# A change to a kernel

A Trainium2 kernel in Tile. Each change is traced through the code before it is run; then its result is given, and at the end why.

## The inputs

From the reference program:

~~~python
kernel_name = 'mk_conv_preact_d4_conv_nhwc192_a2f46e'
~~~

The reference program's inputs, by name, type and shape:

~~~text
x: float32 [8, 56, 56, 192]
L0_conv_p_w: float32 [576, 192]
L0_conv_p_b: float32 [576]
L0_conv_q_w: float32 [576, 192]
L0_conv_q_b: float32 [576]
L0_conv_v_w: float32 [576, 192]
L0_conv_v_b: float32 [576]
L0_conv_o_w: float32 [192, 576]
L0_conv_o_b: float32 [192]
L0_conv_slope: float32 [1, 576]
L0_conv_t1_w0: float32 [32, 1]
L0_conv_t1_b0: float32 [32]
L0_conv_t1_ws: float32 [3, 32, 32]
L0_conv_t1_bs: float32 [3, 32]
L0_conv_t1_wo: float32 [576, 32]
L0_conv_t1_bo: float32 [576]
L0_conv_t2_w0: float32 [32, 1]
L0_conv_t2_b0: float32 [32]
L0_conv_t2_ws: float32 [3, 32, 32]
L0_conv_t2_bs: float32 [3, 32]
L0_conv_t2_wo: float32 [576, 32]
L0_conv_t2_bo: float32 [576]
L1_conv_Wv: float32 [192, 192]
L1_conv_Wa: float32 [192, 486]
L1_conv_ba: float32 [486]
L1_conv_Wp: float32 [192, 192]
L1_conv_bp: float32 [192]
L2_conv_W_uv: float32 [192, 896]
L2_conv_b_uv: float32 [896]
L2_conv_gq_g: float32 [128]
L2_conv_gq_b: float32 [128]
L2_conv_gk_g: float32 [128]
L2_conv_gk_b: float32 [128]
L2_conv_lq_g: float32 [128]
L2_conv_lq_b: float32 [128]
L2_conv_lk_g: float32 [128]
L2_conv_lk_b: float32 [128]
L2_conv_rel_bias: float32 [225]
L2_conv_W_proj: float32 [384, 192]
L2_conv_b_proj: float32 [192]
L3_conv_A: float32 [192, 192]
L3_conv_Bv: float32 [192]
L3_conv_Cv: float32 [192]
L3_conv_Dv: float32 [192]
L3_conv_res_scale: float32 [1]
~~~

## The kernel

This version passes the check below. Parts that the changes do not touch are left out, as marked.

~~~python
from contextlib import ExitStack
import numpy as np
import concourse.bass as bass
import concourse.tile as tile
from concourse import mybir
F32 = mybir.dt.float32
AF = mybir.ActivationFunctionType
ALU = mybir.AluOpType
AX = mybir.AxisListType
PSUM = bass.MemoryType.PSUM
DRAM = bass.MemoryType.DRAM
C = 192
CP = 96
H = 56
HW = H * H
EPS = 1e-5
class Ctx:
    def __init__(self, tc):
        self.tc, self.nc, self.n = tc, tc.nc, 0
    def tile(self, pool, shape, tag, bufs=None):
        self.n += 1
        kw = {} if bufs is None else {"bufs": bufs}
        return pool.tile(list(shape), F32, tag=tag, name=f"{tag}_{self.n}", **kw)
def dma_queue(nc, i):
    return (nc.sync, nc.scalar)[i % 2]
class GroupNorm:
    def __init__(self, cx, es, gmat):
        self.cx = cx
        nc = cx.nc
        pool = es.enter_context(cx.tc.tile_pool(name="gn_c", bufs=1))
        self.g = cx.tile(pool, [CP, CP], "gmat")
        nc.sync.dma_start(self.g, gmat)
        self.eps = cx.tile(pool, [CP, 1], "eps")
        nc.vector.memset(self.eps, EPS)
        self.small = es.enter_context(cx.tc.tile_pool(name="gn_s", bufs=2))
    def __call__(self, xt, psum, tag="gn"):
        cx, nc = self.cx, self.cx.nc
        rstd = cx.tile(self.small, [CP, 2], "rstd")
        nbias = cx.tile(self.small, [CP, 2], "nbias")
        st = cx.tile(self.small, [CP, 2, 7, 6], "st")
        mv = cx.tile(self.small, [CP, 2, 2], "mv")
        for k in range(2):
            for j in range(7):
                nc.vector.bn_stats(st[:, k, j, :], xt[:, k, j * 448 : (j + 1) * 448])
            nc.vector.bn_aggr(mv[:, k, :], st[:, k, :, :].rearrange("p a b -> p (a b)"))
        mean = cx.tile(self.small, [CP, 2], "mean")
        nc.vector.tensor_copy(mean, mv[:, :, 0])
        gm = cx.tile(psum, [CP, 2], tag)
        nc.tensor.matmul(gm, self.g, mean, start=True, stop=True)
        gms = cx.tile(self.small, [CP, 2], "gms")
        nc.vector.tensor_copy(gms, gm)
        dev = cx.tile(self.small, [CP, 2], "dev")
        nc.vector.tensor_tensor(dev, mean, gms, ALU.subtract)
        nc.vector.tensor_tensor(dev, dev, dev, ALU.mult)
        nc.vector.tensor_tensor(dev, dev, mv[:, :, 1], ALU.add)
        gv = cx.tile(psum, [CP, 2], tag)
        nc.tensor.matmul(gv, self.g, dev, start=True, stop=True)
        sd = cx.tile(self.small, [CP, 2], "sd")
        nc.scalar.activation(sd, gv, AF.Sqrt, bias=self.eps)
        nc.vector.reciprocal(rstd, sd)
        nc.vector.scalar_tensor_tensor(nbias, gms, -1.0, rstd, ALU.mult, ALU.mult)
# ... lines 62 to 261 stand in the diff
    v[111] = 0.0
# ... lines 263 to 280 stand in the diff
            f"{t}_w0": i[f"{p}{t}_w0"].reshape(32, 1),
            f"{t}_b0": i[f"{p}{t}_b0"].reshape(32, 1),
# ... lines 283 to 289 stand in the diff
    return bass.AP(ap.tensor, ap.offset, [list(ap.ap[0]), *(list(d) for d in dims)])
def layer1(cx, xin, xout, w, consts):
    tc, nc = cx.tc, cx.nc
    B = len(xin)
    HD, KK, HEADS = 32, 9, 6
    N = 28
    NX = 14
    NG = 8
    NT, NR = 7, 4
    TW = NR * N
    NP = NX * KK
    W1 = H + 1
    HK = HEADS * KK
    scale = 0.25 * HD ** (-0.5)
    with ExitStack() as es:
        gn = GroupNorm(cx, es, consts["gmat"])
        cp = es.enter_context(tc.tile_pool(name="l1c", bufs=1))
        dp = es.enter_context(tc.tile_pool(name="l1d", bufs=3, space=DRAM))
        wv = cx.tile(cp, [CP, 2, C], "wv")
        nc.sync.dma_start(wv, w["Wv"].rearrange("(k p) c -> p k c", p=CP))
        wa = cx.tile(cp, [CP + 1, 2, KK * HK], "wa")
        nc.scalar.dma_start(wa[0:CP], w["Wa"].rearrange("(k p) c -> p k c", p=CP))
        nc.scalar.dma_start(wa[CP : CP + 1, 0], w["ba"])
        wp = cx.tile(cp, [CP, 2, C], "wp")
        nc.sync.dma_start(wp, w["Wp"].rearrange("(k p) c -> p k c", p=CP))
        bp = cx.tile(cp, [CP, 2], "bp")
        nc.scalar.dma_start(bp, w["bp"])
        xcs = [cx.tile(cp, [CP, 2, 2 * NR, N, KK], f"xc{i}") for i in range(2)]
        for xc in xcs:
            nc.vector.memset(xc[:, :, :, 0, :], 0.0)
        pools = [cx.tile(cp, [CP + 1, 2, 2 * NR, N], f"pool{i}") for i in range(2)]
        for pool4 in pools:
            nc.vector.memset(pool4[CP : CP + 1, 0], 4.0)
        bds = [cx.tile(cp, [NP, NG, NX, HK], f"bd{i}") for i in range(2)]
        for bd in bds:
            nc.gpsimd.memset(bd, 0.0)
        xp = es.enter_context(tc.tile_pool(name="l1x", bufs=2))
        wk = es.enter_context(tc.tile_pool(name="l1w", bufs=2))
        ps = es.enter_context(tc.tile_pool(name="l1p", bufs=2, space=PSUM))
        def load(b):
            xt = cx.tile(xp, [CP, 2, HW], "xt")
            for k in range(2):
                nc.sync.dma_start(xt[:, k], xin[b][:, k])
            return xt
        def patches(c):
            b, t0, nt, _ = chunks[c]
            xc, pool4 = xcs[c % 2], pools[c % 2]
            xt, (rstd, nbias) = xts[b], norms[b]
            y0, ny = NR * t0, NR * nt
            if t0 == 0:
                nc.gpsimd.memset(xc[:, :, 0, :, 0:3], 0.0)
            for k in range(2):
                s, o = rstd[:, k : k + 1], nbias[:, k : k + 1]
                v = xt[:, k].rearrange("p (y x) -> p y x", x=H)
                for q in range(KK):
                    i, j = divmod(q, 3)
# ... lines 346 to 348 left out
                    src = v[:, row : row + 2 * (ny - ry) - 1 : 2, x0 : x0 + 2 * (N - rx) - 1 : 2]
                    dst = xc[:, k, ry:ny, rx:, q]
                    if k == 0:
                        nc.scalar.activation(dst, src, AF.Identity, bias=o, scale=s)
                    else:
                        affine(nc.vector, dst, src, s, o)
                acc = pool4[0:CP, k, 0:ny]
                p = [xc[:, k, 0:ny, :, q] for q in (4, 5, 7, 8)]
                nc.gpsimd.tensor_tensor(acc, p[0], p[1], ALU.add)
                nc.gpsimd.tensor_tensor(acc, acc, p[2], ALU.add)
                nc.gpsimd.tensor_tensor(acc, acc, p[3], ALU.add)
        def attention(n):
            c, r0 = place[n]
            pool4 = pools[c % 2]
            pa = cx.tile(ps, [TW, HK, KK], "b")
            for k in range(2):
                nk = CP + 1 - k
                nc.tensor.matmul(
                    pa,
                    pool4[0:nk, k, r0 : r0 + NR, :],
                    wa[0:nk, k, :],
# ... lines 370 to 372 left out
            shape = [TW, HK, KK]
            top = cx.tile(wk, [TW, HK], "top")
            nc.vector.tensor_reduce(top, pa, AX.X, ALU.max)
            at = cx.tile(wk, shape, "at")
            nc.vector.tensor_tensor(at, pa, top.unsqueeze(2).to_broadcast(shape), ALU.subtract)
            nc.scalar.activation(at, at, AF.Exp, scale=scale)
            den = cx.tile(wk, [TW, HK], "den")
            nc.vector.tensor_reduce(den, at, AX.X, ALU.add)
            nc.vector.reciprocal(den, den)
            aq = cx.tile(wk, [TW, KK, HK], "aq")
            nc.vector.tensor_tensor(
                aq.rearrange("n q f -> n f q"), at, den.unsqueeze(2).to_broadcast(shape), ALU.mult
            )
            ad = cx.tile(dp, [TW, KK, HK], "ad")
            nc.sync.dma_start(ad, aq)
            return ad
        def spread(n, ad):
            bd = bds[n % 2]
            av = ad.rearrange("(g x) q f -> x q g f", x=NX)
            for x in range(NX):
                nc.sync.dma_start(bd[x * KK : (x + 1) * KK, :, x, :], av[x])
        def values(n):
            c, r0 = place[n]
            xc = xcs[c % 2]
            v = cx.tile(wk, [NP, NG, C], "v")
            for r in range(NR):
                pv = cx.tile(ps, [NP, 2, C], "v")
                for u in range(2):
                    for k in range(2):
                        nc.tensor.matmul(
                            pv[:, u, :],
                            xc[:, k, r0 + r, u * NX : (u + 1) * NX, :],
# ... lines 405 to 408 left out
                nc.scalar.copy(v[:, 2 * r : 2 * r + 2, :], pv)
            return v
        def attend(n, v, before):
            bd = bds[n % 2]
            now = [cx.tile(ps, [CP, 8, W1], f"y{c}") for c in range(2)]
            for g in range(NG):
                r, half = divmod(g, 2)
                x0 = N * half
                parts = []
                if r:
                    parts.append((now, 2 * r - 1, 0, 3))
                else:
                    parts.append((now, 0, 1, 2))
                    if before is not None:
                        parts.append((before, 7, 0, 1))
                for banks, row, i0, ni in parts:
                    for c in range(2):
                        for j0, nj in ((0, 2), (2, 1)):
                            for u in range(3):
                                h = 3 * c + u
                                rows = slice(u * HD, (u + 1) * HD)
                                nc.tensor.matmul(
                                    sub(banks[c][rows, row, x0 + j0 :], (2, NX), (W1, ni), (1, nj)),
                                    v[:, g, h * HD : (h + 1) * HD],
                                    sub(bd[:, g, 0, h * KK + 3 * i0 + j0 :], (HK, NX), (3, ni), (1, nj)),
                                    start=(g == 0 and banks is now and j0 == 0),
                                    stop=True,
                                    skip_group_check=True,
                                )
            return now
        def fold(xt, t, banks):
            ys = cx.tile(wk, [CP, 2, 8, H], "ys")
            for c in range(2):
                nc.scalar.copy(ys[:, c], banks[c][:, :, 1:])
            for m in range(2):
                pf = cx.tile(ps, [CP, 8 * H], "b")
                for k in range(2):
                    nc.tensor.matmul(
                        pf, wp[:, k, m * CP : (m + 1) * CP], ys[:, k], start=(k == 0), stop=(k == 1)
                    )
                xv = xt[:, m, t * 8 * H : (t + 1) * 8 * H]
                nc.vector.scalar_tensor_tensor(xv, pf, bp[:, m : m + 1], xv, ALU.add, ALU.add)
        def store(b, xt):
# ... lines 452 to 467 left out
        banks = None
        for n, (b, t) in enumerate(strips):
# ... lines 470 to 483 left out
            banks = now
# ... lines 485 to 497 left out
def layer2(cx, xin, xout, w, consts):
    tc, nc = cx.tc, cx.nc
    B = len(xin)
    E, S, WT = 384, 128, 64
    NCH = (HW + 127) // 128
    UNITS = [(4 * u, min(4, NCH - 4 * u)) for u in range((NCH + 3) // 4)]
    with ExitStack() as es:
        gn = GroupNorm(cx, es, consts["gmat"])
        cp = es.enter_context(tc.tile_pool(name="l2c", bufs=1))
        dp = es.enter_context(tc.tile_pool(name="l2d", bufs=1, space=DRAM))
# ... lines 508 to 510 left out
        def load(pool, b):
            xt = cx.tile(pool, [CP, 2, HW], "xt")
            for k in range(2):
                nc.sync.dma_start(xt[:, k], xin[b][:, k])
            return xt
        def normalize(b, xt, xw):
            for k in range(2):
                s, o = norms[:, b, 0, k : k + 1], norms[:, b, 1, k : k + 1]
                for r in range(7):
                    src = xt[:, k, r * 448 : (r + 1) * 448].rearrange("p (i v j) -> p v i j", i=8, j=8)
                    dst = xw[0:CP, k, r * 448 : (r + 1) * 448].rearrange("p (v i j) -> p v i j", i=8, j=8)
                    if r % 2:
                        nc.scalar.activation(dst, src, AF.Identity, bias=o, scale=s)
                    else:
                        affine(nc.vector, dst, src, s, o)
        with ExitStack() as ps1:
            c1 = ps1.enter_context(tc.tile_pool(name="l2c1", bufs=1))
            xp = ps1.enter_context(tc.tile_pool(name="l2x1", bufs=2))
            wk = ps1.enter_context(tc.tile_pool(name="l2w1", bufs=3))
            psa = ps1.enter_context(tc.tile_pool(name="l2a1", bufs=3, space=PSUM))
            psk = ps1.enter_context(tc.tile_pool(name="l2k1", bufs=1, space=PSUM))
# ... lines 532 to 602 left out
        c2 = es.enter_context(tc.tile_pool(name="l2c2", bufs=1))
        psb = es.enter_context(tc.tile_pool(name="l2b", bufs=8, space=PSUM))
# ... lines 605 to 614 left out
        bias = cx.tile(c2, [128, WT], "bias")
# ... lines 616 to 624 left out
        tables = []
        with tc.tile_pool(name="l2t", bufs=1) as tp:
# ... lines 627 to 643 left out
        xp = es.enter_context(tc.tile_pool(name="l2x", bufs=2))
        wp = es.enter_context(tc.tile_pool(name="l2xw", bufs=1))
        wk = es.enter_context(tc.tile_pool(name="l2w", bufs=2))
        n_unit = 0
        xt = load(xp, 0)
# ... lines 649 to 777 left out
def layer3(cx, xin, xout, w, consts):
    tc, nc = cx.tc, cx.nc
    B = len(xin)
    G = 2 if B % 2 == 0 else 1
    NS = G * H + G
    with ExitStack() as es:
        gn = GroupNorm(cx, es, consts["gmat"])
        cp = es.enter_context(tc.tile_pool(name="l3c", bufs=1))
# ... lines 786 to 793 left out
        bv, cv = vec[:, 0, :], vec[:, 1, :]
        xp = es.enter_context(tc.tile_pool(name="l3x", bufs=2))
        hp = es.enter_context(tc.tile_pool(name="l3h", bufs=1))
        wk = es.enter_context(tc.tile_pool(name="l3w", bufs=2))
        psc = es.enter_context(tc.tile_pool(name="l3p", bufs=3, space=PSUM))
        psg = es.enter_context(tc.tile_pool(name="l3g", bufs=2, space=PSUM))
        def load(g):
            xt = cx.tile(xp, [CP, 2, G, HW], "xt")
            for i in range(G):
                for k in range(2):
                    nc.sync.dma_start(xt[:, k, i], xin[g * G + i][:, k])
            return xt
# ... lines 806 to 829 left out
        def step(h, t):
            ps = cx.tile(psc, [CP, 2, NS], "h")
            for m in range(2):
                for k in range(2):
                    nc.tensor.matmul(
                        ps[:, m, :],
                        am[:, k, m * CP : (m + 1) * CP],
                        h[:, k, t - 1, :],
                        start=(k == 0),
                        stop=(k == 1),
                    )
            nc.vector.tensor_tensor(h[:, :, t, :], ps, h[:, :, t, :], ALU.add)
# ... lines 842 to 857 left out
        xt = load(0)
        for g in range(B // G):
            nxt = load(g + 1) if g + 1 < B // G else None
            hh = cx.tile(hp, [CP, 2, H, NS], "hh")
# ... lines 862 to 877 left out
    cx = Ctx(tc)
    B = d["x"].shape[0]
    with ExitStack() as es:
        dp = es.enter_context(tc.tile_pool(name="mid", bufs=1, space=DRAM))
# ... lines 882 to 884 left out
        ims.append([out[b] for b in range(B)])
# ... lines 886 to 892 left out
    B = x.shape[0]
# ... lines 894 to 915 left out
~~~

## The check

Each version is built for the chip and then run in the instruction-level simulator with its race detector on. The run must end, and the outputs must be finite and agree with the reference within bounds. A version can fail by a data race, a semaphore race, a deadlock, NaN or inf, wrong values, a read of memory that it has not written, or a refusal by the build. The simulator fills memory that was never written with NaN and refuses most reads of bytes that still belong to an earlier tile. Tile gives a tile its slot at its first write; tiles of one tag take their slots in the order in which the code first writes them, while other ready work may be reordered; a deadlock over slots is found when the kernel is built.

## Change 1, to the kernel above

~~~diff
--- before.py
+++ after.py
@@ -62,200 +62,469 @@
         return rstd, nbias
 def affine(eng, out, in_, scale, bias):
     eng.tensor_scalar(out, in_, scale, bias, ALU.mult, ALU.add)
+CA, CB = 128, 64
+HH, HQ = H // 2, HW // 2
+def image_dma(queue, dram, xa, xb, store=False):
+    parts = [(xa[0:CP], dram[:, 0]), (xa[CP:CA], dram[0 : CA - CP, 1])]
+    for h in range(2):
+        parts.append((xb[h * CB : (h + 1) * CB], dram[CA - CP :, 1, h * HQ : (h + 1) * HQ]))
+    for s, d in parts:
+        if store:
+            queue.dma_start(d, s)
+        else:
+            queue.dma_start(s, d)
+def sub(ap, *dims):
+    return bass.AP(ap.tensor, ap.offset, [list(ap.ap[0]), *(list(d) for d in dims)])
+class GroupNormSplit:
+    def __init__(self, cx, es, gmat):
+        self.cx = cx
+        nc = cx.nc
+        pool = es.enter_context(cx.tc.tile_pool(name="gs_c", bufs=1))
+        self.g = cx.tile(pool, [128, 2, 2, 128], "gmat")
+        nc.sync.dma_start(self.g, gmat)
+        self.eps = cx.tile(pool, [128, 1], "eps")
+        nc.vector.memset(self.eps, EPS)
+        self.small = es.enter_context(cx.tc.tile_pool(name="gs_s", bufs=2))
+    def spread(self, psum, tag, v):
+        nc = self.cx.nc
+        ps = self.cx.tile(psum, [128, 2], tag)
+        for m in range(2):
+            for k in range(2):
+                nc.tensor.matmul(
+                    ps[:, m : m + 1], self.g[:, k, m, :], v[:, k : k + 1], start=(k == 0), stop=(k == 1)
+                )
+        return ps
+    def __call__(self, xa, xb, psum, tag):
+        cx, nc = self.cx, self.cx.nc
+        mv = cx.tile(self.small, [128, 2, 2], "mv")
+        for k, (x, n) in enumerate(((xa, 7), (xb, 4))):
+            st = cx.tile(self.small, [128, n, 6], f"st{k}")
+            w = x.shape[-1] // n
+            for j in range(n):
+                nc.vector.bn_stats(st[:, j, :], x[:, j * w : (j + 1) * w])
+            nc.vector.bn_aggr(mv[:, k, :], st.rearrange("p a b -> p (a b)"))
+        mean = cx.tile(self.small, [128, 2], "mean")
+        nc.vector.tensor_copy(mean, mv[:, :, 0])
+        gms = cx.tile(self.small, [128, 2], "gms")
+        nc.vector.tensor_copy(gms, self.spread(psum, tag, mean))
+        dev = cx.tile(self.small, [128, 2], "dev")
+        nc.vector.tensor_tensor(dev, mean, gms, ALU.subtract)
+        nc.vector.tensor_tensor(dev, dev, dev, ALU.mult)
+        nc.vector.tensor_tensor(dev, dev, mv[:, :, 1], ALU.add)
+        sd = cx.tile(self.small, [128, 2], "sd")
+        nc.scalar.activation(sd, self.spread(psum, tag, dev), AF.Sqrt, bias=self.eps)
+        rstd = cx.tile(self.small, [128, 2], "rstd")
+        nc.vector.reciprocal(rstd, sd)
+        nbias = cx.tile(self.small, [128, 2], "nbias")
+        nc.vector.scalar_tensor_tensor(nbias, gms, -1.0, rstd, ALU.mult, ALU.mult)
+        return rstd, nbias
 def layer0(cx, xin, xout, w, consts):
     tc, nc = cx.tc, cx.nc
     B = len(xin)
-    D1, NDC = 576, 6
+    NS, DS = 9, 64
+    NC = 5
     NP = 112
+    T2, T1 = slice(0, H), slice(64, 64 + H)
     with ExitStack() as es:
-        gn = GroupNorm(cx, es, consts["gmat"])
+        gn = GroupNormSplit(cx, es, w["gmat"])
         cp = es.enter_context(tc.tile_pool(name="l0c", bufs=1))
         dp = es.enter_context(tc.tile_pool(name="l0d", bufs=1, space=DRAM))
-        ident = cx.tile(cp, [H, H], "ident")
-        nc.sync.dma_start(ident, consts["ident"][0:H, 0:H])
-        toep = []
+        np_ = es.enter_context(tc.tile_pool(name="l0n", bufs=2))
+        tp = es.enter_context(tc.tile_pool(name="l0t", bufs=2))
+        wk = es.enter_context(tc.tile_pool(name="l0w", bufs=2))
+        ps1 = es.enter_context(tc.tile_pool(name="l0a", bufs=4, space=PSUM))
+        ps2 = es.enter_context(tc.tile_pool(name="l0b", bufs=2, space=PSUM))
+        def load_raw(b):
+            xa, xb = cx.tile(np_, [CA, HW], "xa"), cx.tile(np_, [128, HQ], "xb")
+            image_dma(nc.sync, xin[b], xa, xb)
+            return xa, xb
+        first = load_raw(0)
+        ident = cx.tile(cp, [128, 128], "ident")
+        nc.sync.dma_start(ident, consts["ident"])
+        wqv = [cx.tile(cp, [128, 9, 128], f"wqv{k}") for k in range(2)]
+        wp = [cx.tile(cp, [128, NC, 128], f"wp{k}") for k in range(2)]
+        for k in range(2):
+            nc.scalar.dma_start(wqv[k], w[f"w_qv{k}"])
+        bqv = cx.tile(cp, [128, 9], "bqv")
+        nc.scalar.dma_start(bqv, w["b_qv"])
+        eds = []
         with ExitStack() as pes:
             pp = pes.enter_context(tc.tile_pool(name="l0p", bufs=1))
-            pps = pes.enter_context(tc.tile_pool(name="l0pp", bufs=2, space=PSUM))
             rpe = cx.tile(pp, [32, NP], "rpe")
             nc.sync.dma_start(rpe, consts["rpe"])
-            sl = cx.tile(pp, [CP, NDC], "sl")
+            sl = cx.tile(pp, [DS, NS], "sl")
             nc.sync.dma_start(sl, w["slope"])
             nc.vector.tensor_scalar(sl, sl, 0.0, 1.0, ALU.max, ALU.min)
             nc.vector.tensor_scalar(sl, sl, 1.0 - 0.95, 0.95, ALU.mult, ALU.add)
-            decay = cx.tile(pp, [CP, NDC, NP], "decay")
+            decay = cx.tile(pp, [DS, NP, NS], "decay")
             nc.vector.memset(decay, 1.0)
-            nc.vector.tensor_copy(decay[:, :, 56], sl)
-            nc.vector.tensor_copy(decay[:, :, 54], sl)
+            nc.vector.tensor_copy(decay[:, 56, :], sl)
+            nc.vector.tensor_copy(decay[:, 54, :], sl)
             n = 1
             while n < 55:
                 m = min(n, 55 - n)
-                for dc in range(NDC):
-                    by = decay[:, dc, 55 + n : 56 + n]
-                    nc.vector.tensor_scalar(
-                        decay[:, dc, 56 + n : 56 + n + m], decay[:, dc, 56 : 56 + m], by, None, ALU.mult
-                    )
-                    nc.vector.tensor_scalar(
-                        decay[:, dc, 55 - n - m : 55 - n], decay[:, dc, 55 - m : 55], by, None, ALU.mult
-                    )
+                by = decay[:, 55 + n : 56 + n, :].to_broadcast([DS, m, NS])
+                nc.vector.tensor_tensor(
+                    decay[:, 56 + n : 56 + n + m, :], decay[:, 56 : 56 + m, :], by, ALU.mult
+                )
+                nc.vector.tensor_tensor(
+                    decay[:, 55 - n - m : 55 - n, :], decay[:, 55 - m : 55, :], by, ALU.mult
+                )
                 n += m
             for t in (1, 2):
-                w0 = cx.tile(pp, [32, 1], f"w0{t}")
-                b0 = cx.tile(pp, [32, 1], f"b0{t}")
-                ws = cx.tile(pp, [32, 3, 32], f"ws{t}")
-                bs = cx.tile(pp, [32, 3], f"bs{t}")
-                wo = cx.tile(pp, [32, D1], f"wo{t}")
-                bo = cx.tile(pp, [CP, NDC], f"bo{t}")
+                w0 = cx.tile(pp, [32, 1], "mw0")
+                b0 = cx.tile(pp, [32, 1], "mb0")
+                ws = cx.tile(pp, [32, 3, 32], "mws")
+                bs = cx.tile(pp, [32, 3], "mbs")
+                wo = cx.tile(pp, [32, NS * DS], "mwo")
+                bo = cx.tile(pp, [DS, NS], "mbo")
                 for i, (dst, name) in enumerate(
                     ((w0, "w0"), (b0, "b0"), (ws, "ws"), (bs, "bs"), (wo, "wo"), (bo, "bo"))
                 ):
                     dma_queue(nc, i).dma_start(dst, w[f"t{t}_{name}"])
-                hh = cx.tile(pp, [32, NP], f"h{t}", bufs=2)
+                hh = cx.tile(pp, [32, NP], "mh", bufs=2)
                 affine(nc.vector, hh, rpe, w0, b0)
                 nc.vector.tensor_scalar(hh, hh, 0.0, None, ALU.max)
                 for i in range(3):
-                    ps = cx.tile(pps, [32, NP], "mlp")
+                    ps = cx.tile(ps1, [32, NP], "b")
                     nc.tensor.matmul(ps, ws[:, i, :], hh, start=True, stop=True)
-                    hh = cx.tile(pp, [32, NP], f"h{t}", bufs=2)
+                    hh = cx.tile(pp, [32, NP], "mh", bufs=2)
                     nc.vector.tensor_scalar(hh, ps, bs[:, i : i + 1], 0.0, ALU.add, ALU.max)
-                e = cx.tile(pp, [CP, NDC, NP], f"e{t}")
-                for dc in range(NDC):
-                    ps = cx.tile(pps, [CP, NP], "mlpo")
-                    nc.tensor.matmul(ps, wo[:, dc * CP : (dc + 1) * CP], hh, start=True, stop=True)
+                e = cx.tile(pp, [DS, NS, NP], f"e{t}")
+                for s in range(NS):
+                    ps = cx.tile(ps1, [DS, NP], "b")
+                    nc.tensor.matmul(ps, wo[:, s * DS : (s + 1) * DS], hh, start=True, stop=True)
                     nc.vector.scalar_tensor_tensor(
-                        e[:, dc, :], ps, bo[:, dc : dc + 1], decay[:, dc, :], ALU.add, ALU.mult
+                        e[:, s, :], ps, bo[:, s : s + 1], decay[:, :, s], ALU.add, ALU.mult
                     )
-                ed = cx.tile(dp, [CP, NDC, NP], f"ed{t}")
-                nc.sync.dma_start(ed, e)
-                tx = cx.tile(dp, [H, NDC, CP, H], f"tx{t}")
-                for j in range(H):
-                    dma_queue(nc, j).dma_start(
-                        tx[j], ed[:, :, 55 - j : 111 - j].rearrange("p k i -> k p i")
+                ed = cx.tile(dp, [NS * DS + 1, NP], f"ed{t}")
+                nc.sync.dma_start(ed[0 : NS * DS].rearrange("(s d) o -> d s o", d=DS), e)
+                nc.sync.dma_start(ed[NS * DS :], e[0:1, 0, :])
+                eds.append(ed)
+        xp = es.enter_context(tc.tile_pool(name="l0x", bufs=1))
+        tables = [cx.tile(dp, [2, H, DS, H], f"tt{s}") for s in range(NS)]
+        for k in range(2):
+            nc.scalar.dma_start(wp[k], w[f"w_p{k}"])
+        bp = cx.tile(cp, [128, NC], "bp")
+        nc.scalar.dma_start(bp, w["b_p"])
+        wo = cx.tile(cp, [128, NC, C], "wo")
+        nc.scalar.dma_start(wo, w["w_o"])
+        bo = cx.tile(cp, [128, 2], "bo")
+        nc.scalar.dma_start(bo, w["b_o"])
+        qv = cx.tile(cp, [128, H, 120], "qv")
+        nc.vector.memset(qv[:, :, H:64], 0.0)
+        qq = cx.tile(cp, [120, DS, H], "qq")
+        for _ in range(4):
+            z = cx.tile(ps1, [128, 512], "b")
+            nc.vector.memset(z, 0.0)
+        def normalize(xa, xb):
+            rstd, nbias = gn(xa, xb, ps1, "b")
+            for k, x in enumerate((xa, xb)):
+                affine(nc.vector, x, x, rstd[:, k : k + 1], nbias[:, k : k + 1])
+        def toeplitz(b, s):
+            tt = cx.tile(tp, [120, DS, H], "tt")
+            if b:
+                for r, rows in enumerate((T2, T1)):
+                    nc.sync.dma_start(tt[rows], tables[s][r])
+                return tt
+            n = DS // 4
+            for u in range(4):
+                st = cx.tile(wk, [120, n, NP], "st", bufs=1)
+                for r, rows in enumerate((T2, T1)):
+                    ed = eds[1 - r]
+                    at = ed.offset + (s * DS + u * n) * NP
+                    src = bass.AP(ed.tensor, at, [[1, H], [1, n * NP]])
+                    nc.sync.dma_start(st[rows].rearrange("p d o -> p (d o)"), src)
+                    nc.gpsimd.tensor_copy(tt[rows, u * n : (u + 1) * n, :], st[rows, :, 0:H])
+            for r, rows in enumerate((T2, T1)):
+                nc.sync.dma_start(tables[s][r], tt[rows])
+            return tt
+        def project(xn, c, g):
+            n = 7 * H
+            sqv = []
+            tail = c == NC - 1
+            def gates(m):
+                j = 2 * c + m
+                ps = cx.tile(ps2, [128, 2, 512], "c")
+                for h in range(2):
+                    at = h * HQ + g * n
+                    nc.tensor.matmul(
+                        ps[:, h, 0:n], wqv[0][:, j, :], xn[0][:, at : at + n], start=True, stop=False
                     )
-                toep.append(tx)
-        wqv = cx.tile(cp, [CP + 1, 2, NDC, C], "wqv")
-        nc.sync.dma_start(wqv[0:CP], w["w_qv"].rearrange("(k p) c d -> p k c d", p=CP))
-        nc.scalar.dma_start(wqv[CP : CP + 1, 0], w["b_qv"])
-        wp = cx.tile(cp, [CP, 2, D1], "wp")
-        nc.sync.dma_start(wp, w["w_p"].rearrange("(k p) d -> p k d", p=CP))
-        bp = cx.tile(cp, [CP, NDC], "bp")
-        nc.scalar.dma_start(bp, w["b_p"])
-        wo = cx.tile(cp, [CP, NDC, C], "wo")
-        nc.scalar.dma_start(wo, w["w_o"].rearrange("(k p) c -> p k c", p=CP))
-        bo = cx.tile(cp, [CP, 2], "bo")
-        nc.scalar.dma_start(bo, w["b_o"])
-        xs = cx.tile(cp, [CP + 1, 2, H, 120], "xs")
-        nc.vector.memset(xs[:, :, :, H:64], 0.0)
-        nc.vector.memset(xs[CP : CP + 1, 0, :, 0:H], 1.0)
-        nc.vector.memset(xs[CP : CP + 1, 0, :, 64:120], 1.0)
-        lt = cx.tile(cp, [120, CP, H], "lt")
-        rt = cx.tile(cp, [120, CP, H], "rt")
-        nc.gpsimd.memset(lt[32:64], 0.0)
-        nc.gpsimd.memset(rt[32:64], 0.0)
-        ot = cx.tile(cp, [H, H, CP], "ot")
-        xp = es.enter_context(tc.tile_pool(name="l0x", bufs=2))
-        wk = es.enter_context(tc.tile_pool(name="l0w", bufs=2))
-        psa = es.enter_context(tc.tile_pool(name="l0a", bufs=2, space=PSUM))
-        psb = es.enter_context(tc.tile_pool(name="l0b", bufs=4, space=PSUM))
-        def load(b):
-            xt = cx.tile(xp, [CP, 2, HW], "xt")
+                for h in range(2):
+                    rows = slice(h * CB, (h + 1) * CB)
+                    nc.tensor.matmul(
+                        ps[:, h, 0:n], wqv[1][rows, j, :], xn[1][rows, g * n : (g + 1) * n],
+                        start=False, stop=True,
+                    )
+                if tail:
+                    for i, name in enumerate("qv"):
+                        t = cx.tile(wk, [128, 2, n], f"s{name}")
+                        rows = slice(i * DS, (i + 1) * DS)
+                        nc.scalar.activation(
+                            t[0:DS], ps[rows, :, 0:n], AF.Silu, bias=bqv[rows, j : j + 1]
+                        )
+                        sqv.append(t[0:DS])
+                else:
+                    t = cx.tile(wk, [128, 2, n], "sq" if m == 0 else "sv")
+                    nc.scalar.activation(t, ps[:, :, 0:n], AF.Silu, bias=bqv[:, j : j + 1])
+                    sqv.append(t)
+                if len(sqv) == 2:
+                    multiply()
+            def multiply():
+                rows = slice(0, DS if tail else 128)
+                nc.vector.tensor_tensor(
+                    sub(qv[rows, 7 * g :, 64 + H - 1 :], (HH * 120, 2), (120, 7), (-1, H)),
+                    *(t.rearrange("p u (h w) -> p u h w", w=H) for t in sqv), ALU.mult,
+                )
+                for u in range(2):
+                    eng = nc.vector if g == 3 and u else nc.gpsimd
+                    eng.tensor_tensor(
+                        sub(qv[rows, :, H - 1 - 7 * g - HH * u :], (120, H), (-1, 7)),
+                        *(t[:, u].rearrange("p (h w) -> p w h", w=H) for t in sqv), ALU.mult,
+                    )
+            return [lambda m=m: gates(m) for m in range(1 if tail else 2)]
+        def turn(s, k, ps=None):
+            e = s % 2 * DS
+            ps = cx.tile(ps1, [120, DS, 8], "b") if ps is None else ps
+            for i in range(8):
+                nc.tensor.transpose(
+                    ps[:, :, i], qv[e : e + DS, 8 * k + i, :], ident[e : e + DS, e : e + DS]
+                )
+            return lambda: keep(k, ps)
+        def keep(k, ps):
+            dst = qq[:, :, 8 * k : 8 * k + 8]
+            if k % 2:
+                nc.scalar.copy(dst, ps)
+            else:
+                nc.vector.tensor_copy(dst, ps)
+        def ahead(s):
+            ps = cx.tile(ps2, [128, 2, 512], "c")
             for k in range(2):
-                nc.sync.dma_start(xt[:, k], xin[b][:, k])
-            return xt
-        def normalize(xt):
-            rstd, nbias = gn(xt, psb, "b")
-            for k in range(2):
-                v = xt[:, k].rearrange("p (h w) -> p h w", w=H)
-                s, o = rstd[:, k : k + 1], nbias[:, k : k + 1]
-                affine(nc.vector, xs[0:CP, k, :, 64:120], v, s, o)
-                nc.scalar.activation(
-                    xs[0:CP, k, :, 0:H].rearrange("p w h -> p h w"), v, AF.Identity, bias=o, scale=s
+                kept.append(turn(s, k, ps[0:120, k].rearrange("p (d i) -> p d i", i=8)))
+        def convolve(s, tt, ot, between):
+            tail = s == NS - 1
+            for r in range(2 if tail else 1):
+                banks = [cx.tile(ps1, [128, 8, H], "b") for _ in range(4)]
+                def product(rows, k, v, u, first):
+                    d = (r * 32 if tail else u * 32) + 8 * k + v
+                    a, b = (qq, tt) if rows is T2 else (tt, qq)
+                    nc.tensor.matmul(
+                        banks[k][u * 64 : u * 64 + H, v, :], a[rows, d, :], b[rows, d, :],
+                        start=(first and v == 0), stop=True, skip_group_check=True,
+                    )
+                for i, (k2, k1) in enumerate(((0, 2), (1, 3), (2, 0), (3, 1))):
+                    if i == 2:
+                        for f in between[r]:
+                            f()
+                    for v in range(8):
+                        for u in range(1 if tail else 2):
+                            product(T2, k2, v, u, i < 2)
+                            product(T1, k1, v, u, i < 2)
+                for k in (2, 0, 3, 1):
+                    if tail:
+                        dst = ot[0:H, :, r * 32 + 8 * k : r * 32 + 8 * k + 8]
+                        src = banks[k][0:H].rearrange("p d h -> p h d")
+                    else:
+                        d0 = s % 4 * 32 + 8 * k
+                        dst, src = ot[:, d0 : d0 + 8, :], banks[k][0:120]
+                    if k % 2:
+                        nc.scalar.copy(dst, src)
+                    else:
+                        nc.vector.tensor_copy(dst, src)
+        def add(m, j, x, ps):
+            if j == 0:
+                nc.vector.scalar_tensor_tensor(x, ps, bo[:, m : m + 1], x, ALU.add, ALU.add)
+            else:
+                nc.vector.tensor_tensor(x, ps, x, ALU.add)
+        def post(j, xn, ot, acc):
+            n = 4 * H
+            def gate(g):
+                pss = [cx.tile(ps2, [128, 2, 512], "c") for _ in range(2)]
+                for u in range(2):
+                    for h in range(2):
+                        at = h * HQ + g * n
+                        nc.tensor.matmul(
+                            pss[u][:, h, 0:n], wp[0][:, 2 * j + u, :], xn[0][:, at : at + n],
+                            start=True, stop=False,
+                        )
+                for u in range(2):
+                    for h in range(2):
+                        rows = slice(h * CB, (h + 1) * CB)
+                        nc.tensor.matmul(
+                            pss[u][:, h, 0:n], wp[1][rows, 2 * j + u, :],
+                            xn[1][rows, g * n : (g + 1) * n], start=False, stop=True,
+                        )
+                sps = []
+                for u in range(2):
+                    sp = cx.tile(wk, [128, 2, n], f"sp{u}")
+                    nc.scalar.activation(
+                        sp, pss[u][:, :, 0:n], AF.Silu, bias=bp[:, 2 * j + u : 2 * j + u + 1]
+                    )
+                    sps.append(sp)
+                pt = cx.tile(ps2, [128, 2, 512], "c")
+                for h in range(2):
+                    for i in range(4):
+                        nc.tensor.transpose(
+                            pt[:, h, i * 120 : (i + 1) * 120],
+                            ot[:, :, h * HH + 4 * g + i],
+                            ident[0:120, 0:120],
+                        )
+                pos = []
+                for u in range(2):
+                    po = cx.tile(wk, [128, 2, 4, H], f"po{u}")
+                    src = pt[:, :, 0:480].rearrange("p h (i c) -> p h i c", c=120)
+                    nc.vector.tensor_tensor(
+                        po, sps[u].rearrange("p h (i c) -> p h i c", c=H),
+                        src[:, :, :, u * 64 : u * 64 + H], ALU.mult,
+                    )
+                    pos.append(po.rearrange("p h i c -> p h (i c)"))
+                return pos
+            def out(g, pos):
+                pa = cx.tile(ps1, [128, 2, n], "b")
+                for u in range(2):
+                    nc.tensor.matmul(
+                        pa, wo[:, 2 * j + u, 0:CA], pos[u], start=(u == 0), stop=(u == 1)
+                    )
+                pb = cx.tile(ps1, [128, n], "b")
+                for u in range(2):
+                    for h in range(2):
+                        nc.tensor.matmul(
+                            pb[h * CB : (h + 1) * CB], wo[:, 2 * j + u, CA:], pos[u][:, h, :],
+                            start=(u == 0), stop=(u == 1), skip_group_check=True,
+                        )
+                xv = acc[0].rearrange("p (h c) -> p h c", h=2)[:, :, g * n : (g + 1) * n]
+                add(0, j, xv, pa)
+                add(1, j, acc[1][:, g * n : (g + 1) * n], pb)
+            state = {}
+            def step(g):
+                if g < 7:
+                    state[g] = gate(g)
+                if g:
+                    out(g - 1, state.pop(g - 1))
+            return [lambda g=g: step(g) for g in range(8)]
+        def post_tail(xn, ot, acc):
+            n = 7 * H
+            sides = [slice(p * DS, (p + 1) * DS) for p in range(2)]
+            def rows(x, r0, p):
+                return x.rearrange("p (i two w) -> p i two w", two=2, w=H)[:, r0 : r0 + 7, p, :]
+            def step(g):
+                ps = cx.tile(ps2, [128, 2, 512], "c")
+                for h in range(2):
+                    for p in range(2):
+                        nc.tensor.matmul(
+                            ps[sides[p], h, 0:n], wp[0][:, NC - 1, 0:DS],
+                            rows(xn[0], h * 14 + g * 7, p),
+                            start=True, stop=False, skip_group_check=True,
+                        )
+                for p in range(2):
+                    for h in range(2):
+                        nc.tensor.matmul(
+                            ps[sides[p], h, 0:n], wp[1][sides[h], NC - 1, 0:DS],
+                            rows(xn[1][sides[h]], g * 7, p),
+                            start=False, stop=True, skip_group_check=True,
+                        )
+                sp = cx.tile(wk, [128, 2, n], "sq")
+                nc.scalar.activation(sp, ps[:, :, 0:n], AF.Silu, bias=bp[:, NC - 1 : NC])
+                pt = cx.tile(ps2, [128, 2, 512], "c")
+                for h in range(2):
+                    for i in range(7):
+                        r = h * HH + g * 14 + 2 * i
+                        nc.tensor.transpose(
+                            pt[:, h, i * H : (i + 1) * H],
+                            ot[0:H, r : r + 2, :].rearrange("p i d -> p (i d)"),
+                            ident[0:H, 0:H],
+                        )
+                po = cx.tile(wk, [128, 2, n], "sv")
+                nc.vector.tensor_tensor(po, sp, pt[:, :, 0:n], ALU.mult)
+                for h in range(2):
+                    pas = [cx.tile(ps1, [128, n], "b") for _ in range(2)]
+                    for p in range(2):
+                        nc.tensor.matmul(
+                            pas[p], wo[sides[p], NC - 1, 0:CA], po[sides[p], h, :], start=True, stop=True
+                        )
+                    for p in range(2):
+                        add(0, NC - 1, rows(acc[0], h * 14 + g * 7, p), pas[p].rearrange("p (i w) -> p i w", w=H))
+                pbs = [cx.tile(ps1, [128, n], "b") for _ in range(2)]
+                for h in range(2):
+                    for p in range(2):
+                        nc.tensor.matmul(
+                            pbs[p][sides[h]], wo[sides[p], NC - 1, CA:], po[sides[p], h, :],
+                            start=True, stop=True, skip_group_check=True,
+                        )
+                for p in range(2):
+                    add(1, NC - 1, rows(acc[1], g * 7, p), pbs[p].rearrange("p (i w) -> p i w", w=H))
+            return [lambda g=g: step(g) for g in range(2)]
+        def merge(a, b):
+            n = max(len(a), len(b))
+            for i in range(n):
+                for x in (a, b):
+                    for f in x[i * len(x) // n : (i + 1) * len(x) // n]:
+                        f()
+        def new_acc(b):
+            acc = cx.tile(xp, [CA, HW], "acca"), cx.tile(xp, [128, HQ], "accb")
+            image_dma(nc.sync, xin[b], *acc)
+            return acc
+        es.enter_context(tc.manual_schedule(engines={mybir.EngineType.PE}))
+        xn = first
+        normalize(*xn)
+        tt = toeplitz(0, 0)
+        for g in range(4):
+            merge(project(xn, 0, g), [])
+        fill, after, nxt, kept = [], None, None, []
+        for b in range(B):
+            acc = None
+            for s in range(NS):
+                even, end = s % 2 == 0, s == NS - 1
+                last = b == B - 1
+                for f in kept:
+                    f()
+                hold = 2 if end and last else 0
+                merge(
+                    [lambda k=k: turn(s, k)() for k in range(len(kept), 7)], fill[: len(fill) - hold]
                 )
-        def load_toeplitz(dc):
-            nc.sync.dma_start(lt[0:H], toep[1][:, dc])
-            nc.sync.dma_start(rt[64:120], toep[0][:, dc])
-        def qv(dc, g):
-            ps = cx.tile(psa, [120, 2, 512], "qv")
-            for u in range(4):
-                i = 4 * g + u
-                for k in range(2):
-                    nk = CP + 1 - k
-                    nc.tensor.matmul(
-                        ps[:, u // 2, (u % 2) * C : (u % 2 + 1) * C],
-                        xs[0:nk, k, i, :],
-                        wqv[0:nk, k, dc, :],
-                        start=(k == 0),
-                        stop=(k == 1),
-                    )
-            sq = cx.tile(wk, [120, 2, 2, 2, CP], "sq")
-            nc.scalar.activation(
-                sq.rearrange("p a b c d -> p a (b c d)"), ps[:, :, 0 : 2 * C], AF.Silu
-            )
-            sv = sq.rearrange("p a b c d -> p (a b) c d")
-            for eng, dst, r in ((nc.vector, rt, 0), (nc.gpsimd, lt, 64)):
-                eng.tensor_tensor(
-                    dst[r : r + H, :, 4 * g : 4 * g + 4].rearrange("p d i -> p i d"),
-                    sv[r : r + H, :, 0, :],
-                    sv[r : r + H, :, 1, :],
-                    ALU.mult,
-                )
-        def convolve():
-            for g in range(12):
-                ps = cx.tile(psb, [H, 8, H], "b")
-                for u in range(8):
-                    d = 8 * g + u
-                    nc.tensor.matmul(ps[:, u, :], lt[:, d, :], rt[:, d, :], start=True, stop=True)
-                dst = ot[:, :, 8 * g : 8 * g + 8].rearrange("p w d -> p d w")
-                if g % 3 == 2:
-                    nc.scalar.copy(dst, ps)
+                fill, kept = fill[len(fill) - hold :], []
+                if after is not None:
+                    image_dma(nc.sync, xout[b - 1], *after, store=True)
+                    after = None
+                if s == 0:
+                    acc = new_acc(b)
+                    if not last:
+                        nxt = load_raw(b + 1)
+                if s == 5 and not last:
+                    normalize(*nxt)
+                if not (end and last):
+                    t_next = toeplitz(b + end, (s + 1) % NS)
+                if s % 4 == 0:
+                    ot = cx.tile(cp, [H, H, DS] if end else [120, 128, H], "ot")
+                if end and last:
+                    between = [fill[0:1], fill[1:2]]
+                elif even and not end:
+                    between = [[lambda: ahead(s + 1)]]
                 else:
-                    nc.vector.tensor_copy(dst, ps)
-        def post(xt, dc, g):
-            pt = cx.tile(psb, [CP, 8, H], "b")
-            for u in range(8):
-                nc.tensor.transpose(pt[:, u, :], ot[:, 8 * g + u, :], ident)
-            pp = cx.tile(psb, [CP, 8, H], "b")
-            for k in range(2):
-                nc.tensor.matmul(
-                    pp,
-                    wp[:, k, dc * CP : (dc + 1) * CP],
-                    xs[0:CP, k, 8 * g : 8 * g + 8, 0:H],
-                    start=(k == 0),
-                    stop=(k == 1),
-                )
-            sp = cx.tile(wk, [CP, 8, H], "sp")
-            nc.scalar.activation(sp, pp, AF.Silu, bias=bp[:, dc : dc + 1])
-            po = cx.tile(wk, [CP, 8, H], "po")
-            nc.vector.tensor_tensor(po, sp, pt, ALU.mult)
-            for m in range(2):
-                py = cx.tile(psb, [CP, 8, H], "b")
-                nc.tensor.matmul(py, wo[:, dc, m * CP : (m + 1) * CP], po, start=True, stop=True)
-                xv = xt[:, m].rearrange("p (h w) -> p w h", w=H)[:, 8 * g : 8 * g + 8, :]
-                if dc == 0:
-                    nc.vector.scalar_tensor_tensor(xv, py, bo[:, m : m + 1], xv, ALU.add, ALU.add)
-                else:
-                    nc.vector.tensor_tensor(xv, py, xv, ALU.add)
-        xt = load(0)
-        for b in range(B):
-            normalize(xt)
-            nxt = load(b + 1) if b + 1 < B else None
-            for dc in range(NDC):
-                load_toeplitz(dc)
-                for g in range(14):
-                    qv(dc, g)
-                    if dc and g % 2:
-                        post(xt, dc - 1, g // 2)
-                convolve()
-            for g in range(7):
-                post(xt, NDC - 1, g)
-            for k in range(2):
-                nc.scalar.dma_start(xout[b][:, k], xt[:, k])
-            xt = nxt
+                    c = 0 if end else s // 2 + 1
+                    steps = [f for g in range(4) for f in project(nxt if end else xn, c, g)]
+                    n = 2 if end else 1
+                    merge(steps[:-n], [])
+                    between = [[f] for f in steps[-n:]]
+                convolve(s, tt, ot, between)
+                fill = post(s // 4, xn, ot, acc) if s in (3, 7) else []
+                tt = t_next
+            fill, after = post_tail(xn, ot, acc), acc
+            xn = nxt
+        merge(fill, [])
+        image_dma(nc.sync, xout[B - 1], *after, store=True)
 def gn_matrix():
     g = np.zeros((CP, CP), np.float32)
     for i in range(0, CP, 6):
         g[i : i + 6, i : i + 6] = 1.0 / 6.0
     return g
+def gn_matrix_split():
+    group = np.arange(C) // 6
+    of = np.stack([group[:CA], np.tile(group[CA:], 2)])
+    g = (of[:, :, None, None] == of[None, None]).astype(np.float32)
+    g *= np.array([1 / 6, 1 / 12], np.float32)[:, None, None, None]
+    return g.transpose(1, 0, 2, 3)
 def rpe_row():
     k = np.arange(112)
     v = np.where(k < 55, -(k + 1.0), k - 55.0)
@@ -263,18 +532,37 @@
     return np.broadcast_to(v.astype(np.float32), (32, 112)).copy()
 def lay_l0(i):
     p = "L0_conv_"
+    q, v = i[p + "q_w"].T, i[p + "v_w"].T
+    cols = []
+    for c in range(4):
+        cols += [(q, range(128 * c, 128 * c + 128)), (v, range(128 * c, 128 * c + 128))]
+    qv = np.stack(
+        [a[:, list(r)] for a, r in cols] + [np.concatenate([q[:, 512:], v[:, 512:]], axis=1)], axis=1
+    )
+    bq, bv = i[p + "q_b"], i[p + "v_b"]
+    bqv = np.stack(
+        [(bq if n % 2 == 0 else bv)[list(r)] for n, (_, r) in enumerate(cols)]
+        + [np.concatenate([bq[512:], bv[512:]])],
+        axis=1,
+    )
+    sub, d = np.divmod(np.arange(128), 32)
+    order = [256 * j + 64 * sub + 32 * u + d for j in range(2) for u in range(2)]
+    order.append(512 + np.arange(128) % 64)
+    pw, ow = i[p + "p_w"].T, i[p + "o_w"].T
+    wp = np.stack([pw[:, o] for o in order], axis=1)
+    twice = lambda a: np.concatenate([a[CA:], a[CA:]])
+    bo = i[p + "o_b"]
     out = {
-        "w_qv": np.concatenate(
-            [i[p + "q_w"].T.reshape(C, 6, CP), i[p + "v_w"].T.reshape(C, 6, CP)], axis=2
-        ),
-        "b_qv": np.concatenate(
-            [i[p + "q_b"].reshape(1, 6, CP), i[p + "v_b"].reshape(1, 6, CP)], axis=2
-        ),
-        "w_p": i[p + "p_w"].T,
-        "b_p": i[p + "p_b"].reshape(6, CP).T,
-        "w_o": i[p + "o_w"].T,
-        "b_o": i[p + "o_b"].reshape(2, CP).T,
-        "slope": i[p + "slope"].reshape(6, CP).T,
+        "w_qv0": qv[:CA],
+        "w_qv1": twice(qv),
+        "b_qv": bqv,
+        "w_p0": wp[:CA],
+        "w_p1": twice(wp),
+        "b_p": np.stack([i[p + "p_b"][o] for o in order], axis=1),
+        "w_o": np.stack([ow[o] for o in order], axis=1),
+        "b_o": np.stack([bo[:CA], np.tile(bo[CA:], 2)], axis=1),
+        "slope": i[p + "slope"].reshape(9, 64).T,
+        "gmat": gn_matrix_split(),
     }
     for t in ("t1", "t2"):
         out |= {
@@ -283,7 +571,7 @@
             f"{t}_ws": i[f"{p}{t}_ws"].transpose(2, 0, 1),
             f"{t}_bs": i[f"{p}{t}_bs"].T,
             f"{t}_wo": i[f"{p}{t}_wo"].T,
-            f"{t}_bo": i[f"{p}{t}_bo"].reshape(6, CP).T,
+            f"{t}_bo": i[f"{p}{t}_bo"].reshape(9, 64).T,
         }
     return {n: np.ascontiguousarray(a) for n, a in out.items()}
 def sub(ap, *dims):
~~~

### Trace

1. Hunks in order.
 - New constants CA=128, CB=64, HH=28, HQ=1568, and helpers `image_dma` and `sub`. Channels 0..127 go to `xa`; the last 64 go to `xb` as two half images on two partition halves.
 - New `GroupNormSplit` with pools gs_c and gs_s and a four-block `gmat`.
 - `layer0` is rewritten: pools l0n, l0t, l0w, l0x, l0c; PSUM pools l0a (`ps1`, 4 buffers, tag "b") and l0b (`ps2`, 2 buffers, tag "c"); DRAM tiles `ed`, `tt{s}`; hand ordering of PE by `manual_schedule`.
 - `gn_matrix_split` and new weight layouts in `lay_l0`, including the reshaped `t*_bo`.

2. GroupNormSplit. Does the weighting hold? Block k=0 holds full images and has weight 1/6. Block k=1 holds each channel twice as half images and has weight 1/12. A group's six channels sum to weight 1, also for the group that straddles channel 128. For a half image, the mean deviation is measured from the group mean, so the variance sum is right. `bn_stats` widths are 3136/7=448 and 1568/4=392, both whole. `spread` starts and stops each column before the next column starts, so a cleared bit loses no open sum.

3. Toeplitz source. `ed` has 577 rows of 112. `at` is at most 560*112=62720, and the last element read is 62720+55+1791=64566, below 64624. The extra row is written by `ed[NS * DS :]`, so the tail is not unwritten. Row p of `tt` holds e[d, p+i]. `qv` is stored reversed (64+55 downward), so p=55-j gives e[55-j+i], the old index. This closes on `sub(qv[rows, 7 * g :, 64 + H - 1 :], ...)`. Later images read `tables[s]`, which were stored at b=0 for every s.

4. SBUF total, since many large tiles live together, in bytes per partition.
 - l0n: 2*(12544+6272)=37632. l0x: 18816.
 - l0c: ident 512, wqv 9216, wp 5120, wo 3840, qv 26880, qq 14336, ot 28672, small tiles 96, giving 88672.
 - l0t: 28672. l0w: sq and sv 12544, st 7168, sp 7168, po 7168, giving 34048.
 - GroupNorm: 2080+1024=3104.
 - The sum is 210944 against about 208 KiB. It fits by about 1,900. The temporary l0p, about 16 KiB, precedes l0x and is smaller than it.

5. PSUM space. A "b" tile is at most one bank (8*56=448 words), so l0a takes 4 banks. A "c" tile is 2*512 words, two banks, so l0b takes 4. All 8 banks are in use and l0a has exactly four slots.

6. Written bits in `convolve`. For k=0,1 the first writes come from T2, and for k=2,3 from T1. The v=0 product starts with `first`, once for u=0 (quadrants 0,1) and once for u=1 (quadrants 2,3). Columns v=1..7 then find clear bits and overwrite, and passes i=2,3 add. The sums are right. Row tiles: within a pass T2 and T1 write different banks (0/2, 1/3, 2/0, 3/1), which respects the row-tile rule of the Trainium skill's PSUM page. A bank changes row tile only after a whole intervening pass; matmuls complete in program order.

7. Rows 56..63 of `banks[k][0:120]` are read by the copies, yet products write only 0:56 and 64:120. Four `z` tiles memset the slots beforehand, so the bytes are finite. They nevertheless belong to an earlier tile when read. Under the stated check this is suspect and would show in simulation, at the first `convolve` with s=0. It stays open as a candidate for G.

8. Slot lifetimes with PE order fixed. Ordinary trips first, at s=0. `turn` takes a "b" tile and its `keep` releases it. Then `convolve` takes four "b" tiles, all first written in passes i=0 (banks 0,2) and i=1 (banks 1,3). At i=2 the `between` work runs. For even s it is `ahead`, one "c" tile, kept until the next trip's `kept` calls. For odd s it is `gates(m)`, one "c" tile released by its Silu. Neither asks for a "b" slot.

9. Middle trips, s=4..7: the `fill` steps of `post(0)` run in the `merge` before `convolve`. There `out` takes `pa` and `pb` from "b", and `add` releases them, while no convolve bank is open. `hold` is 0. This closes on `fill[: len(fill) - hold]`.

10. Last trip: b=B-1, s=8. After s=7, `fill = post(1, ...)` has eight steps. `hold = 2`, so the merge runs steps 0..5 and `fill` keeps steps 6 and 7. Then `between = [fill[0:1], fill[1:2]]`. In `convolve` with r=0, four banks are made with `cx.tile(ps1, [128, 8, H], "b")`, and passes 0 and 1 write all four. At i=2 `f()` is step(6): `gate(6)` uses three "c" tiles, whose releases come from Silu and the multiply, so it advances. Then comes `out(g - 1, state.pop(g - 1))`, that is out(5), with `pa = cx.tile(ps1, [128, 2, n], "b")`.

11. Can `pa` get a slot? Its first write needs one of the four "b" slots. Each is held by a convolve bank, whose only reader is the copy after the four-pass loop. That copy needs the products of pass 2 or 3: bank 2 gets T2 and bank 0 gets T1 in i=2; banks 3 and 1 get theirs in i=3. Those products are issued on PE after `pa`'s matmul. If PE could be reordered, they could go first, but `tc.manual_schedule(engines={mybir.EngineType.PE})` covers this region. Its body is not printed; by its name it keeps PE in code order. The cycle is then: `pa` matmul waits for a bank release, the release waits for a copy, the copy waits for later PE products, and those wait behind `pa`. The tail only halves u; it still makes four banks. The trip occurs for every B, because the last image always reaches s=8.

12. Remaining places. `post_tail` uses two `pas` and then two `pbs` tiles at a time, each read by `add` before more are needed beyond four. Its row-tile writes go to distinct banks (bank h with row h, bank p with row p). Weight orders agree: order 256j+64sub+32u+d matches `d0 = s % 4 * 32 + 8k` with u at partition 64u. The output DMA of `after` is issued at the next image's s=1, since `fill` for the tail runs at s=0 and the store follows that merge; on s=0 the merge precedes the store too, so the data are complete.

13. Weighing. The slot cycle of step 11 is met while the kernel is built, before any simulated read, and does not depend on data. The stale rows of step 7 would come only in simulation. The main doubt is the unseen meaning of `manual_schedule`. The forecast is a deadlock over the "b" slots in the last `convolve`.

Verdict before the run: it deadlocks (chance of passing: 14 in 100).

### Result

The version deadlocked.

~~~text
DeadlockException: Deadlock detected!
Tile b_2894_23288 (needed by I-23289, InstMatmult from kernel.py::386) is waiting for a slot of tag 'b' of pool 'l0a' (bufs=4); all of that tag's slots are held by b_2883_23225, b_2884_23226, b_2885_23227, b_2886_23228.
If the tiles on a line above must be live at the same time, raise bufs= for their tag or give some of them another tag.
  line 1199, in kernel: with tile.TileContext(nc) as tc:
~~~

## Trying a fix

Steps 10 and 11 found this fault. The waiting tile b_2894 is `pa` of out(5), first written by matmul I-23289 inside the last `convolve`; holders b_2883 to b_2886 are its four banks, filling bufs=4 of tag 'b' in 'l0a'. The same step's `pb` needs mending too: `out` must draw on the two 'c' slots.

~~~diff
--- before.py
+++ after.py
@@ -382,10 +382,10 @@
                 return pos
             def out(g, pos):
-                pa = cx.tile(ps1, [128, 2, n], "b")
+                pa = cx.tile(ps2, [128, 2, n], "c")
                 for u in range(2):
                     nc.tensor.matmul(
                         pa, wo[:, 2 * j + u, 0:CA], pos[u], start=(u == 0), stop=(u == 1)
                     )
-                pb = cx.tile(ps1, [128, n], "b")
+                pb = cx.tile(ps2, [128, n], "c")
                 for u in range(2):
                     for h in range(2):
~~~

The held steps now need only 'c' slots. Those are released by Silu, the multiply and `add`, all fed by earlier matmuls, so no wait reaches the open banks. Both tiles fit the existing two-bank slots, and PSUM stays at 8 banks. The old `ot` is last read by gate(6), before the new `ot` is written. The main risk is step 7: rows 56 to 63 of the banks rest on the `z` memsets, and the simulator may refuse them. Chance of passing: 66 in 100.

The patched version failed with a data race.

~~~text
PsumBankConflict: PSUM bank conflict (core 0): PE WRITE(b_155_543) and the earlier PE WRITE(b_155_543) both use PSUM bank 0, partitions 0-31, and nothing orders them: the earlier instruction is PE instruction #150 and engine PE is only synchronized with PE instructions through #120. PSUM collision: two Tensor Engine matmuls from different row tiles (stationary operands at SBUF partitions 64 and 0, tiling mode 64x64) write the same PSUM bank quadrant (partitions 0-55 and 0-55) without ordering. The PE array runs different row tiles of one tiling mode concurrently; on trn2 this is NRT error 1004 (PSUM_COLLISION) at 4 or more fp32 columns per matmul and silently wrong sums at 1-2 columns. Order the two with a semaphore wait, or put them on different banks. (neuron-cc's scheduler fences such pairs, in a pass concourse does not run; Tile serializes the accesses to each PSUM bank.)
[cut]
~~~

### A second try, on top of the first

The slot deadlock is gone; a race it hid now shows, and step 6 judged it safe. The printed message, cut at its end, names PE writes to b_155_543 in bank 0, partitions 0-31, from operands at partitions 64 and 0; PE is synchronized only through #120, the earlier write is #150. These fit `convolve`: `banks[2]` gets T1 in pass 0 and T2 in pass 2; `banks` 0, 1 and 3 likewise change row tile two passes later. The pairs `((0, 2), (1, 3), (2, 0), (3, 1))` with unfenced `product` calls set it off. Queue order does not serialize row tiles. A repair must supply a wait: a VectorE read of each bank between passes 1 and 2. Rows 56 to 63, read later but owned by `z`, get their own memset.

~~~diff
--- before.py
+++ after.py
@@ -307,4 +307,8 @@
             for r in range(2 if tail else 1):
                 banks = [cx.tile(ps1, [128, 8, H], "b") for _ in range(4)]
+                for bank in banks:
+                    nc.vector.memset(bank[32:64], 0.0)
+                fence = cx.tile(cp, [128, 4, 8], "fence")
+                nf = H if tail else 120
                 def product(rows, k, v, u, first):
                     d = (r * 32 if tail else u * 32) + 8 * k + v
@@ -316,4 +320,6 @@
                 for i, (k2, k1) in enumerate(((0, 2), (1, 3), (2, 0), (3, 1))):
                     if i == 2:
+                        for k, bank in enumerate(banks):
+                            nc.vector.tensor_copy(fence[0:nf, k, :], bank[0:nf, :, 0])
                         for f in between[r]:
                             f()
~~~

Each read touches every v block, so it waits for the bank's last write of passes 0 and 1, and the second row tile's products wait for the read. It changes no PSUM data or bits. `fence` takes 128 of the 2048 spare bytes. The memset precedes the starting products, which overwrite rows 32 to 55. Other printed row-tile writes keep one 64-row tile per bank. What remains is a further hidden fault, or a rule against the unread `fence`. Chance of passing: 66 in 100.

The patched version passed the check.

The run confirms that slots and row tiles are both in order; it was not made on a chip. The patch cures both faults and gives up `l0a` slots for all of `post`. "`out` must draw" is false: both held steps, with out(5) and out(6), could run before `convolve`. "A repair must supply a wait" is too strict: the message also offers different banks. "rest on the `z` memsets" and "owned by `z`" are false: `turn` tiles overwrite those rows first. "2048 spare bytes" is about 1,850. The memset was never tested alone, so its need is not proven.

## Why change 1 failed

The deadlock rule, whose first half the message gives: a tile that finds every slot of its tag held waits for a release, and, where PE order is fixed by hand, at least one release must not hang on PE work behind that tile's own first write. Here all four did. Before the change, `post` ran between the `qv` groups, outside `convolve`, and PE was not ordered by hand.

The second rule comes from the second message and the Trainium skill's PSUM page: different row tiles may not access one bank at the same time, and software has to order them. Neither queue order nor completion in program order does so; within one tile, Tile adds nothing beyond queue order between two TensorE accesses. The read on VectorE supplies the missing wait, since PE's later products wait for it and it waits for the earlier ones. Before the change, each product contracted all 120 rows, as in `lt[:, d, :], rt[:, d, :]`, so no bank changed row tile.

On a chip. The build stops while the instructions are being ordered, so no program exists and nothing reaches a chip.

The trace in hindsight. The forecast was right; steps 10 and 11 decided it.

False statements:
- Step 4: "small tiles 96" is 128 with 32-byte padding (64+32+32), so the sum is 210976 and about 1,850 bytes remain.
- Step 5: "(8*56=448 words)" is not the largest; `z` and the `turn` tile have 512.
- Step 6: "which respects the row-tile rule" holds within a pass only. Each bank changes row tile two passes later, and the intervening pass puts no order between the two writes.
- Step 7: "so the bytes are finite" does not follow from the `z` memsets, since the `turn` tiles overwrite rows 56..63 before the first `convolve`; what the copies would meet there is transposed `qv` data.
- Step 8: "For even s it is `ahead`" does not hold at s=8 of an image that is not the last; there `between` holds two `gates` calls for the next image, each with one "c" tile.
- Step 9: "Middle trips, s=4..7" is s=4 only; `fill` is empty afterwards.
- Step 12: "issued at the next image's s=1" is s=0, after the merge.

The `manual_schedule` reading was a guess from its name; the first message agrees with it. Whether step 7's stale rows 56..63 would be refused remains unsettled: the patched version writes them by a memset before they are read.

To carry over. When deferred work is interleaved into a loop whose open accumulators fill a PSUM tag, list each tile that the deferred closure first writes, the last image's held steps included. If PE order is fixed by hand, each such tile of that tag needs a slot whose release does not wait for PE work behind the tile's first write: at least one accumulator must have had its last product by then. Then list, for each bank and quadrant, the row tiles of one tiling mode that write it over the whole accumulation, and look for a wait or an explicit drain wherever the row tile changes.
